# A change to a kernel

A Trainium2 kernel in raw Bass. Each change is traced through the code before it is run; then its result is given, and at the end why.

## The inputs

The reference program's inputs, by name, type and shape:

~~~text
L0_attn_x: float32 [2, 1024, 128]
L0_attn_Wq: float32 [4, 128, 128]
L0_attn_bq: float32 [4, 128]
L0_attn_Wk: float32 [4, 128, 128]
L0_attn_bk: float32 [4, 128]
L0_attn_Wv: float32 [4, 128, 128]
L0_attn_bv: float32 [4, 128]
L0_attn_Wo: float32 [4, 128, 128]
L0_attn_bo: float32 [4, 128]
L0_attn_u_bias: float32 [4, 16, 8]
L0_attn_W1: float32 [4, 512, 128]
L0_attn_b1: float32 [4, 512]
L0_attn_W2: float32 [4, 128, 512]
L0_attn_b2: float32 [4, 128]
L0_attn_ln1_w: float32 [4, 128]
L0_attn_ln1_b: float32 [4, 128]
L0_attn_ln2_w: float32 [4, 128]
L0_attn_ln2_b: float32 [4, 128]
L0_ffn_w_router: float32 [8, 128]
L0_ffn_W1: float32 [8, 512, 128]
L0_ffn_b1: float32 [8, 512]
L0_ffn_W2: float32 [8, 128, 512]
L0_ffn_b2: float32 [8, 128]
L0_ffn_Ws1: float32 [512, 128]
L0_ffn_bs1: float32 [512]
L0_ffn_Ws2: float32 [128, 512]
L0_ffn_bs2: float32 [128]
~~~

## The kernel

This version passes the check below. Parts that the changes do not touch are left out, as marked.

~~~python
import concourse.bass as bass
from concourse import mybir
from contextlib import ExitStack
import numpy as np
F32 = mybir.dt.float32
BF16 = mybir.dt.bfloat16
I32 = mybir.dt.int32
ALU = mybir.AluOpType
ACT = mybir.ActivationFunctionType
AX = mybir.AxisListType
B, S, D = 2, 1024, 128
L, NH, DH = 4, 16, 8
FF, E = 512, 8
P = 128
QT = S // P
BLK = 512
NB = S // BLK
TB = BLK // P
G = 4
NQ = NH // G
FT = FF // P
NT = B * QT
EXPERTS = E + 1
SCALE = float(DH) ** -0.5
MOE_SCALE = 1.0 / float(np.sqrt(1 + 2 / E))
NEG = -3.0e38
EPS_OUT, EPS_LAYER = 1e-5, 1e-6
Q_PARTS = (0, 0, 0, 1, 1, 2)
K_PARTS = (0, 1, 2, 0, 1, 0)
Q_RUNS = ((0, 3, 0), (1, 2, 0), (2, 1, 0))
K_RUNS = ((0, 3, 1), (0, 2, 1), (0, 1, 1))
NP = len(Q_PARTS)
REL = NP * DH
SHIFT = 2 * REL
ROWS = SHIFT + 2
UNITS = [(0, 0), (0, 3), (0, 1), (0, 2), (1, 0), (1, 5), (1, 1), (1, 7), (1, 2), (1, 6), (1, 3), (1, 4)]
CHUNKS = [(1, 0, 256), (3, 0, 512), (4, 0, 512), (5, 0, 512), (0, 0, 128), (2, 0, 384), (5, 512, 256),
          (6, 0, 512), (6, 512, 384), (7, 0, 512), (4, 512, 128), (7, 512, 512)]
NU = len(UNITS)
AHEAD = NU + 3
FIRST_OF = [0, 4]
LAST_OF = [3, NU - 1]
WHOLE = 256
LAG = 2
RING = 4
V_COLS = DH + 1
A_USES, A_ACT, A_DVE = 10, 8, 2
A_POOL, A_SPLIT, A_SUB = 4, 6, 3
D_USES, D_ACT, D_DVE = 16, 12, 4
NEWTON = 3
LN_OPS = 2 * QT + 2 + 4 * NEWTON
VA, VD = 8, 8
D_ROW = (4, 6)
D_CONTEXT, D_WO = (8, 9), (10, 11)
D_STATS, D_AGGR, D_NEWTON, D_CENTRE = (12, 13), 14, 15, (18, 19)
D_ROW2 = (19, 20)
D_TURN = (19, 20)
D_UP, D_GELU = (21, 25), 29
D_DOWN = ((31, 31, 31, 31), (32, 33, 34, 35))
A_STATS, A_AGGR, A_NEWTON, A_CENTRE = (36, 37), 38, 39, (42, 43)
A_BLOCK = (44, 49)
A_HIGH, A_MIDDLE = (2, 4, 4), (4, 6, 6)
A_SUBS = (3, 3, 5)
A_ADDS = (5, 5, 7, 7)
PLACES = A_BLOCK[1] + A_ADDS[-1] + 1
F_ADD, F_STATS, F_AGGR, F_ROOT, F_CENTRE = 40, (42, 43), 44, 45, 46
F_TURN, F_ROUTER, F_CHAIN = (50, 51), 52, 53
ROUTER_STEPS = 5 + 3 * E + 3
F_GATES = (F_CHAIN + ROUTER_STEPS, F_CHAIN + ROUTER_STEPS + 1)
F_B2 = (F_GATES[1] + 1, F_GATES[1] + 2)
F_PLACES = F_B2[1] + 1
UP_AT, GELU_AT, DOWN_AT, ACC_AT = (0, 5, 12, 28), (0, 5, 12, 30), (7, 14, 30, 36), (9, 20, 32, 36)
ORDER = np.arange(P).reshape(NQ, G, DH).transpose(0, 2, 1).reshape(P)
def diagonal(u):
    b, t = UNITS[u]
    return t >= TB * b
def span(u):
    b, t = UNITS[u]
    first = max(0, t - TB * b) * P
    return first, BLK - first
MASKED = [u for u in range(NU) if diagonal(u)]
def build(nc, x_d, wa_d, va_d, wd_d, vd_d, rows_d, wr_d, we_d, be_d, ident_d, identb_d, maskb_d, rot_d, kst_d,
          out_d):
    ctx = ExitStack()
    with ctx:
        def sb(name, shape, dt=F32):
            return ctx.enter_context(nc.sbuf_tensor(name, shape, dt))
        def sem(name):
            return ctx.enter_context(nc.semaphore(name))
        scratch = nc.dram_tensor("split_scratch", [B, 3, 3, D, S], BF16, kind="Internal").ap()
# ... lines 91 to 97 left out
        centred = sb("centred", [P, QT, D])
# ... lines 99 to 114 left out
        stats = sb("stats", [P, NT, 6])
        moments = sb("moments", [P, NT, 2])
        var = sb("var", [P, NT])
        rstd = sb("rstd", [P, NT])
# ... lines 119 to 121 left out
        mask_b = sb("mask_b", [P, P], BF16)
        acc = sb("acc", [P, NT, D])
        we = sb("we", [P, 2, 2 * FF])
        inner = [acc[:, :, :].rearrange("p a b -> p (a b)").rearrange("p (f n) -> p f n", f=FT),
                 we[:, :, :].rearrange("p a b -> p (a b)").rearrange("p (f n) -> p f n", f=FT)]
        k_flat = k_stack[:, :, :, :].rearrange("p s g t -> p (s g t)").bitcast(F32)
        inner_last = [k_flat[:, n * FT * BLK:(n + 1) * FT * BLK].rearrange("p (f n) -> p f n", f=FT)
                      for n in range(NB)]
        x_again = q_stack[:, 0, :, :].rearrange("p g t -> p (g t)").bitcast(F32)\
            .rearrange("p (t c) -> p t c", c=D)
        be = sb("be", [P, EXPERTS, FT])
        b1_now = sb("b1_now", [P, 2, FT])
        gate_now = sb("gate_now", [P, 2, NT])
        wr = sb("wr", [P, E])
        b2_rows = sb("b2_rows", [EXPERTS, D])
        logit = sb("logit", [P, NT, E])
        prob_e = sb("prob_e", [P, NT, E])
        rank = sb("rank", [P, NT, E])
        cmp = sb("cmp", [P, NT, E])
        one_col = sb("one_col", [P, NT])
        gates = sb("gates", [P, NT, EXPERTS])
        gates_e = sb("gates_e", [P, EXPERTS, NT])
        flat = work[:, :, :, :].rearrange("p a b c -> p (a b c)")
        x2_t = flat[:, 0:NT * P]
        gates_t = flat[0:EXPERTS, NT * P:2 * NT * P]
        def bank(name):
            return ctx.enter_context(nc.psum_tensor(name, [P, 512], F32))
        bank_max = [bank("bank_max0"), bank("bank_max1")]
        bank_score = [bank("bank_score0"), bank("bank_score1")]
        bank_pv = [bank("bank_pv0"), bank("bank_pv1")]
        bank_small = bank("bank_small")
        bank_proj = bank("bank_proj")
        const_in = sem("const_in")
        x_in = sem("x_in")
        wa_in, wd_in = sem("wa_in"), sem("wd_in")
        stack_in = [sem(f"stack_in{s}") for s in range(NQ)]
        shift_in = [sem(f"shift_in{s}") for s in range(NQ)]
        split_out = sem("split_out")
        init_done = sem("init_done")
        passed = sem("passed")
        score_ready = sem("score_ready")
        exp_done = sem("exp_done")
        mask_done = sem("mask_done")
        pv_done = sem("pv_done")
        pv_read = sem("pv_read")
        max_ready = sem("max_ready")
        max_done = sem("max_done")
        merged = sem("merged")
        small_ready = sem("small_ready")
# ... lines 171 to 182 left out
        bias_added = sem("bias_added")
        ln_a, ln_d, ln_x = sem("ln_a"), sem("ln_d"), sem("ln_x")
        x_normed = sem("x_normed")
        xt_ready, xt_read = sem("xt_ready"), sem("xt_read")
# ... lines 187 to 195 left out
        def n_score(q, u, g):
            return (q * NU + u) * G + g + 1
        def n_exp(q, u, g):
            return (q * NU + u) * G + g + 1 + 2
        def n_mask(q, u):
            return q * len(MASKED) + MASKED.index(u) + 1
        def n_pv(q, u):
            return q * NU + u + 1 + RING
        def n_pv_read(q, b):
            return q * NB + b + 1 + NB
        def n_max(v, g):
            return v * G + g + 1
        def n_max_done(v, g):
            return v * G + g + 1 + 2
        def n_small(q, k):
            return q * 3 + k + 4
        xv = x_d.rearrange("b (t p) c -> p (b t) c", p=P)
        def load_stacks(sp, H, s):
            b = H[1]
            ch = slice(s * G * DH, (s + 1) * G * DH)
            for what, dst, row, runs in ((0, q_stack, 0, Q_RUNS), (1, q_stack, REL, Q_RUNS),
                                         (2, k_stack, 0, K_RUNS)):
                for first, count, step in runs:
                    parts = scratch[b, first:first + (count if step else 1), what, ch, :]\
                        .rearrange("i (d g) t -> i d (g t)", g=G)
                    n = count * DH
                    sp.dma_start(dst[row:row + n, s, :, :].rearrange("p g t -> p (g t)"),
                                 parts.broadcast_to((count, DH, G * S))).then_inc(stack_in[s], 16)
                    row += n
        N_STACK = 16 * 3 * len(Q_RUNS)
        def load_shift(sp, q, s, par):
            sp.wait_ge(neg_done, q * 2 + 2)
            for i in range(2):
                sp.dma_start(q_stack[SHIFT + i:SHIFT + i + 1, s, :, :].rearrange("o g (t c) -> o (g t) c", c=P),
                             neg_top[:, par, i, :]).then_inc(shift_in[s], 16)
        def store_split(sp, H):
            if not isinstance(H[0], int) or H[0] > 0:
                for s in range(NQ):
                    sp.wait_ge(stack_in[s], (H[0] - 1) * N_STACK + 16)
            for n in range(NB):
                for what, ready in ((0, 0), (1, 2), (2, 1)):
                    sp.wait_ge(a_pool[n], H[0] * A_POOL + 2 + ready + 1)
                    sp.dma_start(scratch[H[1], :, what, :, n * BLK:(n + 1) * BLK].rearrange("a c t -> c a t"),
                                 split[:, n, :, what, :]).then_inc(split_out, 16)
            sp.wait_ge(split_out, (H[0] + 1) * (16 * 3 * NB) + 16)
        def load_a_weights(sp, l):
            if isinstance(l, int):
                w, v = wa_d[l], va_d[l]
            else:
                w = wa_d[bass.ds(l, 1)].rearrange("o p n -> (o p) n")
                v = va_d[bass.ds(l, 1)].rearrange("o p n -> (o p) n")
            sp.dma_start(wa[:, :, :].rearrange("p a n -> p (a n)"), w).then_inc(wa_in, 16)
            sp.dma_start(va[:, 0:VA - 1], v).then_inc(wa_in, 16)
        def load_d_weights(sp, l):
            if isinstance(l, int):
                w, v, r = wd_d[l], vd_d[l], rows_d[l:l + 1]
            else:
                w = wd_d[bass.ds(l, 1)].rearrange("o p n -> (o p) n")
                v = vd_d[bass.ds(l, 1)].rearrange("o p n -> (o p) n")
                r = rows_d[bass.ds(l, 1)]
            sp.dma_start(wo[:, :], w[:, 0:D]).then_inc(wd_in, 16)
            sp.dma_start(w1[:, :], w[:, D:D + FF]).then_inc(wd_in, 16)
            sp.dma_start(w2[:, :, :].rearrange("p a n -> p (a n)"), w[:, D + FF:D + 2 * FF]).then_inc(wd_in, 16)
            sp.dma_start(vd[:, :], v).then_inc(wd_in, 16)
            sp.dma_start(rows[:, :, :].rearrange("p a n -> p (a n)"), r.broadcast_to((P, 2 * D)))\
              .then_inc(wd_in, 16)
        N_WA, N_WD = 32, 80
        def sp_half(sp, H, b, layer, before=True, more=True):
            nxt = (H + 1, 1 - b)
            if more and b == 1:
                for done, count in ((a_act, A_ACT), (a_dve_n, A_DVE), (a_ready, A_USES)):
                    sp.wait_ge(done, (H + 1) * count)
                    sp.sem_inc(passed, 1)
                load_a_weights(sp, layer + 1)
            load_shift(sp, H * NQ + 1, 1, 1)
            if not more:
                sp.wait_ge(score_ready, n_score(H * NQ, NU - 1, G - 1))
                sp.dma_start(x_again, xv).then_inc(x_in, 16)
            load_shift(sp, H * NQ + 2, 2, 0)
            if not more:
                sp.wait_ge(d_dve, H * D_DVE)
                for e in range(2):
                    sp.dma_start(we[:, e, :], we_d[e]).then_inc(we_in[e], 16)
            if more:
                store_split(sp, nxt)
                sp.wait_ge(score_ready, n_score(H * NQ, NU - 1, G - 1))
                load_stacks(sp, nxt, 0)
            load_shift(sp, H * NQ + 3, 3, 1)
            if more:
                sp.wait_ge(score_ready, n_score(H * NQ + 1, NU - 1, G - 1))
                load_stacks(sp, nxt, 1)
                sp.wait_ge(score_ready, n_score(H * NQ + 2, NU - 1, G - 1))
                load_stacks(sp, nxt, 2)
                load_shift(sp, H * NQ + 4, 0, 0)
                sp.wait_ge(score_ready, n_score(H * NQ + 3, NU - 1, G - 1))
                load_stacks(sp, nxt, 3)
            if before and b == 0:
                for done, count in ((d_dve, D_DVE), (d_gelu, NB), (bias_added, 2 * NB)):
                    sp.wait_ge(done, H * count)
                    sp.sem_inc(passed, 1)
                load_d_weights(sp, layer)
        def statistics(dve, chain, base, src, t0, n, eps, stages=(0, 1, 2, 3)):
            for half in range(2):
                if half in stages:
                    for t in range(half * n // 2, (half + 1) * n // 2):
                        nc.vector.bn_stats(stats[:, t, :], src[:, t0 + t, :]).then_inc(chain, 1)
            if 2 in stages:
                dve.wait_ge(chain, base + n)
                dve.sem_inc(passed, 1)
                for t in range(n):
                    nc.vector.bn_aggr(moments[:, t, :], stats[:, t, :]).then_inc(chain, 1)
            if 3 in stages:
                first_root(dve, chain, base, n, eps)
                newton_steps(dve, nc.vector, chain, base, n)
        def first_root(dve, chain, base, n, eps):
            dve.wait_ge(chain, base + 2 * n)
            nc.vector.tensor_scalar(var[:, 0:n], moments[:, 0:n, 1], float(eps), None, ALU.add).then_inc(chain, 1)
            dve.wait_ge(chain, base + 2 * n + 1)
            nc.vector.tensor_scalar(rstd[:, 0:n].bitcast(I32), var[:, 0:n].bitcast(I32), -0.5, float(0x5f3759df),
                                    ALU.mult, ALU.add).then_inc(chain, 1)
        def newton_steps(eng, ops, chain, base, n):
            v, r, w = var[:, 0:n], rstd[:, 0:n], newton[:, 0:n]
            for i in range(NEWTON):
                k = base + 2 * n + 2 + 4 * i
                eng.wait_ge(chain, k)
                ops.tensor_tensor(w, r, r, ALU.mult).then_inc(chain, 1)
                eng.wait_ge(chain, k + 1)
                ops.tensor_tensor(w, w, v, ALU.mult).then_inc(chain, 1)
                eng.wait_ge(chain, k + 2)
                eng.sem_inc(passed, 1)
                ops.tensor_scalar(w, w, -0.5, 1.5, ALU.mult, ALU.add).then_inc(chain, 1)
                eng.wait_ge(chain, k + 3)
                ops.tensor_tensor(r, r, w, ALU.mult).then_inc(chain, 1)
        def centre(dst, src, t, ts):
            return nc.vector.tensor_scalar(dst[:, t, :], src[:, ts, :], moments[:, t, 0:1], rstd[:, t:t + 1],
                                           ALU.subtract, ALU.mult)
        def norm_steps(dve, p, H, b, chain, places, normed):
            stat, aggr, newt, cent = places
            stages = [i for i, at in enumerate((*stat, aggr)) if p == at]
            if stages:
                statistics(dve, chain, H * LN_OPS, h, b * QT, QT, EPS_LAYER, stages)
            if p == newt:
                first_root(dve, chain, H * LN_OPS, QT, EPS_LAYER)
            for n in range(NB):
                if p == cent[n]:
                    if n == 0:
                        dve.wait_ge(chain, (H + 1) * LN_OPS)
                    for t in range(n * TB, (n + 1) * TB):
                        last = centre(centred, h, t, b * QT + t)
                    last.then_inc(normed, 1)
        def a_dve(dve, p, H, b, layer):
            norm_steps(dve, p, H, b, ln_a, (A_STATS, A_AGGR, A_NEWTON, A_CENTRE), a_normed)
            if p == A_NEWTON:
                dve.wait_ge(wa_in, (layer + 1) * N_WA)
                nc.vector.tensor_tensor(va[:, 7:8], va[:, 3:4], va[:, 4:5], ALU.add).then_inc(bias_sum, 1)
                dve.wait_ge(bias_sum, H + 1)
                for n in range(NB):
                    dve.wait_ge(a_pool[n], H * A_POOL + 1)
            for n in range(NB):
                tok = slice(n * BLK, (n + 1) * BLK)
                if p == A_BLOCK[n] + 2:
                    dve.wait_ge(a_act, H * A_ACT + 4 * n + 2)
                    nc.vector.scalar_tensor_tensor(work[:, n, 2, :], work[:, n, 0, :], va[:, 2:3], rot[:, 0, tok],
                                                   ALU.add, ALU.mult).then_inc(a_turned, 1)
                    dve.wait_ge(a_ready, H * A_USES + 5 * n + 3)
                    nc.vector.scalar_tensor_tensor(work[:, n, 3, :], bank_proj[:, :], va[:, 7:8],
                                                   rot[:, 1, tok], ALU.add, ALU.mult).then_inc(a_dve_n, 1)
                for k in range(3):
                    if p != A_BLOCK[n] + A_SUBS[k]:
                        continue
                    if k == 0:
                        dve.wait_ge(a_turned, H * NB + n + 1)
                        dve.wait_ge(a_dve_n, H * A_DVE + n + 1)
                        out, y, op = work[:, n, 2, :], work[:, n, 3, :], ALU.add
                    else:
                        what, src = PARTS[k - 1]
                        dve.wait_ge(a_split[n], H * A_SPLIT + k)
                        out, y, op = work[:, n, src, :], split[:, n, 0, what, :], ALU.subtract
                    nc.vector.tensor_tensor(out, out, y, op).then_inc(a_sub[n], 1)
        def a_pe(pe, p, H, b, layer, first=False):
            for n in range(NB):
# ... lines 377 to 395 left out
                else:
                    for t in range(TB):
                        tt = n * TB + t
                        last = nc.tensor.matmul(bank_proj[:, t * P:(t + 1) * P], xn_t[:, tt * P:(tt + 1) * P],
                                                wa[:, 3, :], start=True, stop=True)
                last.then_inc(a_ready, 1)
        PARTS = ((0, 0), (2, 1), (1, 2))
        def a_act_steps(act, p, H, b, layer):
# ... lines 404 to 456 left out
        def d_pe(pe, p, H, b, layer, last_half=False):
            for n in range(NB):
                tok = slice(n * TB, (n + 1) * TB)
                if p == D_CONTEXT[n]:
# ... lines 461 to 469 left out
                    for t in range(TB):
                        last = nc.tensor.transpose(bank_proj[:, t * P:(t + 1) * P],
                                                   context[:, n * TB + t, :, :].rearrange("p h d -> p (h d)"),
                                                   ident[:, :])
                    last.then_inc(d_ready, 1)
                if p == D_WO[n]:
                    pe.wait_ge(d_act, H * D_ACT + NB)
                    if n:
                        pe.wait_ge(d_dve, H * D_DVE + n)
                    for t in range(TB):
                        tt = n * TB + t
                        last = nc.tensor.matmul(bank_proj[:, t * P:(t + 1) * P], d_t[:, tt * P:(tt + 1) * P],
                                                wo[:, :], start=True, stop=True)
                    last.then_inc(d_ready, 1)
                if p == D_TURN[n]:
                    pe.wait_ge(d_normed, H * NB + n + 1)
# ... lines 486 to 489 left out
                    for t in range(TB):
                        last = nc.tensor.transpose(bank_proj[:, t * P:(t + 1) * P], centred[:, n * TB + t, :],
                                                   ident[:, :])
                    last.then_inc(d_ready, 1)
                f = p - D_UP[n]
                if 0 <= f < FT:
# ... lines 496 to 498 left out
                for t in range(TB):
# ... lines 500 to 508 left out
                    if t == TB - 1:
                        last.then_inc(d_ready, 1)
        def d_act_steps(act, p, H, b, layer, last_half=False):
            values_in = inner_last if last_half else inner
# ... lines 513 to 533 left out
            def add_in(n):
                dst = h[:, b * QT + n * TB:b * QT + (n + 1) * TB, :]
                nc.vector.tensor_tensor(dst, dst, bank_proj[:, :].rearrange("p (t c) -> p t c", t=TB), ALU.add)\
                  .then_inc(d_dve, 1)
# ... lines 538 to 566 left out
        def slot_of(v_rel):
            quad, c = divmod(v_rel, NU)
            return quad % NQ, quad % 2, c
        def pe_pass1(pe, H, v_rel):
            s, par, c = slot_of(v_rel)
            qt, k0, n = CHUNKS[c]
            v = H * (NQ * NU) + v_rel
            if c == 0:
                pe.wait_ge(stack_in[s], (H + v_rel // NU // NQ + 1) * N_STACK + 16)
            return [(g, qt, k0, n, v, s) for g in range(G)]
        def pe_pass1_one(pe, item):
            g, qt, k0, n, v, s = item
            pe.wait_ge(max_done, n_max_done(v, g) - 2)
            has_diagonal = k0 + n == (qt + 1) * P
            mm = nc.tensor.matmul(bank_max[g % 2][:, 0:n], q_stack[0:SHIFT, s, g, qt * P:(qt + 1) * P],
                                  k_stack[0:SHIFT, s, g, k0:k0 + n], start=True, stop=not has_diagonal)
            if has_diagonal:
                mm = nc.tensor.matmul(bank_max[g % 2][:, n - P:n], ident_b[:, :], mask_b[:, :],
                                      start=False, stop=True)
            mm.then_inc(max_ready, 1)
        def dve_pass1(dve, H, v_rel, midway=None):
            s, par, c = slot_of(v_rel)
            qt, k0, n = CHUNKS[c]
            v = H * (NQ * NU) + v_rel
            dst = top if k0 == 0 else top2
            for g in range(G):
                dve.wait_ge(max_ready, n_max(v, g))
                nc.vector.reduce_max(dst[:, par, g, qt:qt + 1], bank_max[g % 2][:, 0:n], AX.X).then_inc(max_done, 1)
                if g == 1 and midway:
                    midway()
            if c == NU - 1:
                dve.wait_ge(max_done, n_max_done(v, G - 1))
                nc.vector.tensor_tensor(top[:, par, :, TB:QT], top[:, par, :, TB:QT], top2[:, par, :, TB:QT], ALU.max)\
                  .then_inc(merged, 1)
        def pe_top(pe, q, par, small):
            pe.wait_ge(merged, q + 1)
            if small is not None:
                pe.wait_ge(small_read, small - 1)
            nc.tensor.transpose(bank_small[0:G * QT, 0:P], top[:, par, :, :].rearrange("p g t -> p (g t)"),
                                ident[:, :]).then_inc(small_ready, 1)
        def dve_top(dve, q, par, s, small):
            dve.wait_ge(small_ready, small)
            if q is not None:
                dve.wait_ge(neg_done, q * 2)
            dst = neg_top[:, par, :, :]
            nc.vector.tensor_scalar(dst[:, 0, :], bank_small[0:G * QT, 0:P], -1.0, None, ALU.mult).then_inc(neg_done, 1)
            qq = 0 if q is None else q
            dve.wait_ge(neg_done, qq * 2 + 1)
            nc.vector.scalar_tensor_tensor(dst[:, 1, :], bank_small[0:G * QT, 0:P], -1.0, dst[:, 0, :], ALU.mult,
                                           ALU.subtract).then_inc(neg_done, 1)
            dve.wait_ge(neg_done, qq * 2 + 2)
            dve.sem_inc(small_read, 1)
        def pe_scores(pe, H, s, u):
            b, t = UNITS[u]
            first, n = span(u)
            q = H * NQ + s
            if u == 0:
                pe.wait_ge(shift_in[s], (H + 1) * 32 + (16 if s == NQ - 1 else 0))
            return [(q, s, u, g, t, b * BLK + first, n) for g in range(G)]
        def pe_score_one(pe, item):
            q, s, u, g, t, q0, n = item
            pe.wait_ge(exp_done, n_exp(q, u, g) - 2)
            nc.tensor.matmul(bank_score[g % 2][:, 0:n], k_stack[0:ROWS, s, g, t * P:(t + 1) * P],
                             q_stack[0:ROWS, s, g, q0:q0 + n], start=True, stop=True).then_inc(score_ready, 1)
        def act_exps(act, H, s, u, midway):
            first, n = span(u)
            q = H * NQ + s
            act.wait_ge(pv_done, n_pv(q, u) - RING)
            for g in range(G):
                act.wait_ge(score_ready, n_score(q, u, g))
                nc.scalar.activation(probs[:, u % RING, g, 0:n], bank_score[g % 2][:, 0:n], ACT.Exp, scale=SCALE)\
                  .then_inc(exp_done, 1)
                if g == 1:
                    midway()
        def pool_mask(pool, H, s, u):
            q = H * NQ + s
            pool.wait_ge(exp_done, n_exp(q, u, G - 1))
            pool.sem_inc(passed, 1)
            tile = probs[:, u % RING, :, 0:P]
            nc.gpsimd.affine_select(out=tile, in_=tile, compare_op=ALU.is_ge, fill=0.0, base=0,
                                    pattern=[[0, G], [1, P]], channel_multiplier=-1).then_inc(mask_done, 1)
        def pe_pv(pe, q, b, s, u, halves=(0, 1)):
# ... lines 649 to 651 left out
            if 0 in halves and cut or 1 in halves and not cut:
# ... lines 653 to 656 left out
                if u == FIRST_OF[blk]:
                    pe.wait_ge(pv_read, n_pv_read(q - 1, blk))
            for i, (lo, hi) in enumerate(((0, cut), (cut, n))):
                if i not in halves or lo == hi:
                    continue
                for g in range(G):
                    last = nc.tensor.matmul(bank_pv[blk][32 * g:32 * g + V_COLS, first + lo:first + hi],
                                            values[:, b, t, s * G + g, :], probs[:, u % RING, g, lo:hi],
                                            start=u == FIRST_OF[blk] and lo == 0,
                                            stop=u == LAST_OF[blk] and hi == n)
                if i == 1:
                    last.then_inc(pv_done, 1)
        def act_pv_out(act, q, blk):
            act.wait_ge(pv_done, n_pv(q, LAST_OF[blk]))
            act.wait_ge(small_ready, n_small(q - 1, 2 * blk))
            nc.scalar.activation(context_raw[:, blk, :], bank_pv[blk][:, :], ACT.Copy).then_inc(pv_read, 1)
        def pe_tail(pe, q, blk, before):
            pe.wait_ge(pv_read, n_pv_read(q, blk))
            pe.wait_ge(small_read, before)
            for t in range(TB):
                last = nc.tensor.transpose(bank_small[:, t * P:(t + 1) * P], context_raw[:, blk, t * P:(t + 1) * P],
                                           ident[:, :])
            last.then_inc(small_ready, 1)
        def dve_tail(dve, q, s, blk, ready):
            dve.wait_ge(small_ready, ready)
            got = bank_small[:, :].rearrange("p (t g c) -> p t g c", t=TB, g=G)
            nc.vector.reciprocal(rden[:, :, :], got[:, :, :, DH]).then_inc(rden_done, 1)
            dve.wait_ge(rden_done, q * NB + blk + 1)
            nc.vector.tensor_tensor(context[:, blk * TB:(blk + 1) * TB, s * G:(s + 1) * G, :], got[:, :, :, 0:DH],
                                    rden[:, :, :].unsqueeze(3).broadcast_to((P, TB, G, DH)), ALU.mult)\
              .then_inc(small_read, 1)
        N_X = 2 * NT + 2 + 4 * NEWTON + NT
        def f_pe(pe, p, fb):
            def last_of(products):
                for last in products:
                    pass
                return last
            for n in range(NB):
                tiles = [(t, fb * QT + n * TB + t) for t in range(TB)]
                if p == F_TURN[n]:
                    pe.wait_ge(x_normed, NB * fb + n + 1)
                    if n:
                        pe.wait_ge(xt_read, NB * fb + n)
                    last_of(nc.tensor.transpose(bank_proj[:, t * P:(t + 1) * P], acc[:, tt, :], ident[:, :])
                            for t, tt in tiles).then_inc(xt_ready, 1)
                if p == F_GATES[n]:
                    pe.wait_ge(router, (fb + 1) * ROUTER_STEPS)
                    if n:
                        pe.wait_ge(gates_read, NB * fb + n)
                    last_of(nc.tensor.transpose(bank_proj[0:EXPERTS, t * P:(t + 1) * P], gates[:, tt, :],
                                                ident[:, :]) for t, tt in tiles).then_inc(gates_ready, 1)
                if p == F_B2[n]:
                    pe.wait_ge(gates_read, NB * (fb + 1))
                    if n:
                        pe.wait_ge(b2_read, NB * fb + n)
                    last_of(nc.tensor.matmul(bank_proj[:, t * P:(t + 1) * P], gates_t[:, tt * P:(tt + 1) * P],
                                             b2_rows[:, :], start=True, stop=True)
                            for t, tt in tiles).then_inc(b2_ready, 1)
            if p == F_ROUTER:
                pe.wait_ge(xt_read, NB * (fb + 1))
                last_of(nc.tensor.matmul(bank_proj[:, t * E:(t + 1) * E],
                                         x2_t[:, (fb * QT + t) * P:(fb * QT + t + 1) * P], wr[:, :],
                                         start=True, stop=True) for t in range(QT)).then_inc(router_done, 1)
# ... lines 720 to 730 left out
                    act.wait_ge(gates_ready, m + 1)
                    nc.scalar.activation(gates_t[:, blk], bank_proj[0:EXPERTS, :], ACT.Copy).then_inc(gates_read, 1)
                if p == F_B2[n]:
                    act.wait_ge(b2_ready, m + 1)
                    nc.scalar.activation(acc[:, m * TB:(m + 1) * TB, :],
                                         bank_proj[:, :].rearrange("p (t c) -> p t c", t=TB), ACT.Copy)\
                      .then_inc(b2_read, 1)
            if p == F_CHAIN + 2:
                act.wait_ge(router, fb * ROUTER_STEPS + 2)
                mine = slice(fb * QT, (fb + 1) * QT)
                nc.scalar.activation(prob_e[:, mine, :], logit[:, mine, :], ACT.Exp).then_inc(router_exp, 1)
        def f_dve(dve, p, fb):
            base = N_X + fb * (1 + LN_OPS)
            mine = slice(fb * QT, (fb + 1) * QT)
            if p == F_ADD:
                dve.wait_ge(x_in, 32)
                dve.wait_ge(d_dve, (LAST + fb) * D_DVE)
                nc.vector.tensor_tensor(h[:, mine, :], h[:, mine, :], x_again[:, mine, :], ALU.add).then_inc(ln_x, 1)
            if p == F_STATS[0]:
                dve.wait_ge(ln_x, base + 1)
            stages = [i for i, at in enumerate((*F_STATS, F_AGGR, F_ROOT)) if p == at]
            if stages:
                statistics(dve, ln_x, base + 1, h, fb * QT, QT, EPS_OUT, stages)
            if 0 <= p - F_CENTRE < 4:
                if p == F_CENTRE:
                    dve.wait_ge(ln_x, base + 1 + LN_OPS)
                for t in range(2 * (p - F_CENTRE), 2 * (p - F_CENTRE) + 2):
                    last = nc.vector.tensor_scalar(acc[:, fb * QT + t, :], h[:, fb * QT + t, :],
                                                   moments[:, t, 0:1], rstd[:, t:t + 1], ALU.subtract, ALU.mult)
                if (p - F_CENTRE) % 2:
                    last.then_inc(x_normed, 1)
            k = p - F_CHAIN
            if 0 <= k < ROUTER_STEPS:
# ... lines 764 to 770 left out
        def router_step(k, mine):
# ... lines 772 to 776 left out
            if k == 1:
                return nc.vector.tensor_tensor(logit[:, mine, :], got, wide, ALU.subtract)
            if k == 2:
                return nc.vector.tensor_reduce(one_col[:, mine], pr, AX.X, ALU.add)
# ... lines 781 to 803 left out
        FIRST_TILES = [(0, 0), (0, 1), (1, 0), (1, 1), (0, 2), (0, 3), (1, 2), (1, 3)]
        def up(pe, k, par, n):
            for f in range(FT):
                pe.wait_ge(gelu_done, k * FT + f + 1)
                nc.tensor.matmul(up_banks[f][:, :], we[:, par, f * P:(f + 1) * P],
                                 x2_t[:, n * BLK:(n + 1) * BLK], start=True, stop=True).then_inc(up_ready, 1)
        def gelu(act, k, par, n):
            act.wait_ge(down_ready, k + 1)
            for f in range(FT):
                act.wait_ge(up_ready, k * FT + f + 1)
                nc.scalar.activation(probs[:, 2 + n % 2, f, :], up_banks[f][:, :], ACT.Gelu_apprx_tanh,
                                     bias=b1_now[:, par, f:f + 1]).then_inc(gelu_done, 1)
        def down(pe, k, par, n):
            pe.wait_ge(gelu_done, k * FT + FT + 4)
            pe.wait_ge(acc_done, k + 1)
            for t in range(TB):
                for f in range(FT):
                    last = nc.tensor.matmul(down_banks[n % 2][:, t * P:(t + 1) * P],
                                            probs[:, 2 + n % 2, f, t * P:(t + 1) * P],
                                            we[:, par, FF + f * D:FF + (f + 1) * D],
                                            start=f == 0, stop=f == FT - 1)
            last.then_inc(down_ready, 1)
        def add_up(dve, k, par, n):
            dve.wait_ge(down_ready, k + 3)
            for t in range(TB):
                tt = n * TB + t
                last = nc.vector.scalar_tensor_tensor(acc[:, tt, :], down_banks[n % 2][:, t * P:(t + 1) * P],
                                                      gate_now[:, par, tt:tt + 1], acc[:, tt, :], ALU.mult, ALU.add)
            last.then_inc(acc_done, 1)
        RAW0, TAIL0, TOP, RAW1, TAIL1 = 6, 8, 9, 2, 3
        def v_exists(more, v_rel):
            return more or v_rel < NQ * NU
        def pe_half(pe, H, b, layers, before=True, more=True):
            def place(p):
                if before:
                    d_pe(pe, p, H - 1, 1 - b, layers[0])
                if more:
                    a_pe(pe, p, H + 1, 1 - b, layers[2])
                else:
                    f_pe(pe, p, 0)
# ... lines 844 to 849 left out
                    def pv(half):
                        if u >= LAG:
                            pe_pv(pe, q, b, s, u - LAG, half)
                        elif s > 0 or before:
                            pe_pv(pe, q - 1, b if s else 1 - b, (s - 1) % NQ, u - LAG + NU, half)
# ... lines 855 to 876 left out
        def act_half(act, H, b, layers, before=True, more=True):
            def place(p):
                if before:
                    d_act_steps(act, p, H - 1, 1 - b, layers[0])
                if more:
                    a_act_steps(act, p, H + 1, 1 - b, layers[2])
                else:
                    f_act(act, p, 0)
# ... lines 885 to 893 left out
        def dve_half(dve, H, b, layers, before=True, more=True):
            def place(p):
                if before:
                    d_dve_steps(dve, p, H - 1, 1 - b)
                if more:
                    a_dve(dve, p, H + 1, 1 - b, layers[2])
                else:
                    f_dve(dve, p, 0)
            for s in range(NQ):
                for u in range(NU):
# ... lines 904 to 909 left out
                    if u == TAIL0:
                        dve_tail(dve, q, s, 0, n_small(q, 0))
                    if u == TOP and (more or s < NQ - 1):
                        dve.wait_ge(shift_in[(s - 1) % NQ], (H + 1) * 32 if s > 0 else H * 32 + 16)
                        dve_top(dve, q + 1, (s + 1) % 2, (s + 1) % NQ, n_small(q, 1))
                    if u == TAIL1 and (s > 0 or before):
                        dve_tail(dve, q - 1, (s - 1) % NQ, 1, n_small(q - 1, 2))
                    place(2 * (s * NU + u) + 1)
        def pool_half(pool, H, b, layers, before=True, more=True):
            def place(p):
                if before:
                    d_pool_steps(pool, p, H - 1, 1 - b, layers[0])
                if more:
                    a_pool_steps(pool, p, H + 1, 1 - b)
            for s in range(NQ):
                for u in range(NU):
                    place(2 * (s * NU + u))
                    if diagonal(u):
                        pool_mask(pool, H, s, u)
                    place(2 * (s * NU + u) + 1)
        def run_halves(eng, half):
            half(eng, 0, 0, (0, 0, 0), before=False)
            with eng.Fori(0, L - 1) as l:
                half(eng, l * 2 + 1, 1, (l, l, l + 1))
                half(eng, l * 2 + 2, 0, (l, l + 1, l + 1))
            half(eng, 2 * L - 1, 1, (L - 1, L - 1, L - 1), more=False)
        LAST = 2 * L - 1
        LAST_Q = 2 * L * NQ - 1
        INIT = 5
        N_CONST = 16 * (7 + NQ * G)
        WE = 2 * FF
        block = ctx.enter_context(nc.Block())
        @block.sync
        def _(sp):
            sp.dma_start(h[:, :, :], xv).then_inc(x_in, 16)
            load_a_weights(sp, 0)
            sp.sem_inc(split_out, 16)
            for s in range(NQ):
                sp.sem_inc(stack_in[s], 16)
            sp.sem_inc(shift_in[NQ - 1], 16)
            for dst, src in ((ident[:, :], ident_d), (ident_b[:, :], identb_d), (mask_b[:, :], maskb_d),
                             (rot[:, :, :], rot_d), (wr[:, :], wr_d), (b2_rows[:, :], be_d[:, 0:D]),
                             (be[:, :, :], be_d[:, D:D + FF].rearrange("e (p f) -> p e f", p=P))):
                sp.dma_start(dst, src).then_inc(const_in, 16)
            for s in range(NQ):
                for g in range(G):
                    sp.dma_start(k_stack[REL:ROWS, s, g, :], kst_d).then_inc(const_in, 16)
            load_d_weights(sp, 0)
            store_split(sp, (0, 0))
            for s in range(NQ):
                load_stacks(sp, (0, 0), s)
            load_shift(sp, 0, 0, 0)
            def half(sp, H, b, layers, before=True, more=True):
                sp_half(sp, H, b, layers[1], before, more)
            run_halves(sp, half)
            for e, tiles in ((0, 6), (1, 8)):
                sp.wait_ge(down_ready, tiles + 2)
                sp.dma_start(we[:, e, :], we_d[e + 2]).then_inc(we_in[e], 16)
            with sp.Fori(1, E // 2 - 1) as i:
                for par in range(2):
                    sp.wait_ge(down_ready, (i * 2 + par + 1) * (NB * B) + 2)
                    sp.sem_inc(passed, 1)
                    sp.dma_start(we[:, par, :], we_d[bass.ds(i * 2 + par + 2, 1)].rearrange("o p n -> (o p) n"))\
                      .then_inc(we_in[par], 16)
            sp.wait_ge(down_ready, (E - 1) * (NB * B) + 2)
            sp.dma_start(we[:, 0, :], we_d[E]).then_inc(we_in[0], 16)
            sp.wait_ge(finished, 1)
            sp.dma_start(out_d.rearrange("b (t p) c -> p (b t) c", p=P), acc[:, :, :]).then_inc(out_done, 16)
            sp.wait_ge(out_done, 16)
        @block.gpsimd
        def _(pool):
            for n in range(NB):
                pool.sem_inc(a_pool[n], 1)
            for p in range(PLACES):
                a_pool_steps(pool, p, 0, 0)
            run_halves(pool, pool_half)
            for p in range(DOWN_AT[-1] + 1):
                d_pool_steps(pool, p, LAST, 1, L - 1)
        @block.scalar
        def _(act):
            act.sem_inc(exp_done, 2)
            act.sem_inc(pv_read, 2)
            for p in range(PLACES):
                a_act_steps(act, p, 0, 0, 0)
            run_halves(act, act_half)
            act_pv_out(act, LAST_Q, 1)
            act.sem_inc(gelu_done, 4)
            act.wait_ge(gate_copied, 2)
            for p in range(DOWN_AT[-1] + 1):
                d_act_steps(act, p, LAST, 1, L - 1, last_half=True)
                for k in range(4):
                    if p == GELU_AT[k]:
                        gelu(act, k, *FIRST_TILES[k])
            for p in range(F_GATES[0]):
                f_act(act, p, 1)
            for k in range(4, 8):
                gelu(act, k, *FIRST_TILES[k])
            for p in range(F_GATES[0], F_PLACES):
                f_act(act, p, 1)
            def expert(e, par):
                for n in range(NB * B):
                    gelu(act, e * 4 + n, par, n)
            with act.Fori(1, E // 2) as i:
                for par in range(2):
                    act.wait_ge(gate_copied, i * 2 + par + 1)
                    expert(i * 2 + par, par)
            act.wait_ge(gate_copied, E + 1)
            expert(E, 0)
        @block.tensor
        def _(pe):
            pe.sem_inc(pv_done, RING)
            pe.sem_inc(small_ready, 2)
            pe.wait_ge(const_in, N_CONST)
            pe.wait_ge(init_done, INIT)
            for p in range(PLACES):
                a_pe(pe, p, 0, 0, 0, first=True)
            for v in range(AHEAD):
                for item in pe_pass1(pe, 0, v):
                    pe_pass1_one(pe, item)
                if v == NU - 1:
                    pe_top(pe, 0, 0, None)
            run_halves(pe, pe_half)
            for u in range(NU - LAG, NU):
                pe_pv(pe, LAST_Q, 1, NQ - 1, u)
            pe.sem_inc(down_ready, 2)
            for par in range(2):
                pe.wait_ge(we_in[par], 16)
            pe_tail(pe, LAST_Q, 1, n_small(LAST_Q, 2) - 2)
            for p in range(DOWN_AT[-1] + 1):
                d_pe(pe, p, LAST, 1, L - 1, last_half=True)
                for k in range(4):
                    if p == UP_AT[k]:
                        up(pe, k, *FIRST_TILES[k])
                    if p == DOWN_AT[k]:
                        down(pe, k, *FIRST_TILES[k])
            for p in range(F_GATES[0]):
                f_pe(pe, p, 1)
            up(pe, 4, *FIRST_TILES[4])
            for k in range(5, 8):
                up(pe, k, *FIRST_TILES[k])
                if k < 7:
                    down(pe, k - 1, *FIRST_TILES[k - 1])
            for p in range(F_GATES[0], F_PLACES):
                f_pe(pe, p, 1)
            for k in range(6, 8):
                down(pe, k, *FIRST_TILES[k])
            def expert(e, par, arrived):
                pe.wait_ge(we_in[par], arrived)
                up(pe, e * 4, par, 0)
                for n in range(1, NB * B):
                    up(pe, e * 4 + n, par, n)
                    down(pe, e * 4 + n - 1, par, n - 1)
                down(pe, e * 4 + NB * B - 1, par, NB * B - 1)
            with pe.Fori(1, E // 2) as i:
                for par in range(2):
                    expert(i * 2 + par, par, i * 16 + 16)
            expert(E, 0, 16 * (E // 2 + 1))
        @block.vector
        def _(dve):
            nc.vector.memset(values[:, :, :, :, DH:V_COLS], 1.0).then_inc(init_done, 1)
            for b in bank_pv:
                nc.vector.memset(b[:, :], 0.0).then_inc(init_done, 1)
            nc.vector.memset(gates[:, :, E:E + 1], 1.0).then_inc(init_done, 1)
            nc.vector.memset(gates_e[:, E, :], 1.0).then_inc(init_done, 1)
            dve.sem_inc(max_done, 2)
            dve.sem_inc(small_read, 2)
            dve.wait_ge(x_in, 16)
            statistics(dve, ln_x, 0, h, 0, NT, EPS_OUT)
            n_x = LN_OPS + 2 * QT
            dve.wait_ge(ln_x, n_x)
            for t in range(NT):
                centre(h, h, t, t).then_inc(ln_x, 1)
            dve.wait_ge(ln_x, n_x + NT)
            dve.wait_ge(const_in, N_CONST)
            for p in range(PLACES):
                a_dve(dve, p, 0, 0, 0)
            for v in range(AHEAD):
                dve_pass1(dve, 0, v)
                if v == NU - 1:
                    dve_top(dve, None, 0, 0, 3)
            run_halves(dve, dve_half)
            dve.wait_ge(router, ROUTER_STEPS)
            for e in range(2):
                nc.vector.tensor_copy(b1_now[:, e, :].unsqueeze(1), be[:, e:e + 1, :])
                nc.vector.tensor_copy(gate_now[:, e, 0:QT].unsqueeze(1), gates_e[:, e:e + 1, 0:QT])\
                  .then_inc(gate_copied, 1)
            dve_tail(dve, LAST_Q, NQ - 1, 1, n_small(LAST_Q, 2) - 1)
            dve.sem_inc(acc_done, 2)
            dve.wait_ge(gate_copied, 2)
            dve.wait_ge(b2_read, NB)
            for p in range(DOWN_AT[-1] + 1):
                d_dve_steps(dve, p, LAST, 1)
# ... lines 1102 to 1107 left out
            for e in range(2):
                nc.vector.tensor_copy(gate_now[:, e, QT:NT].unsqueeze(1), gates_e[:, e:e + 1, QT:NT])\
                  .then_inc(gates_late, 1)
            dve.wait_ge(gates_late, 2)
# ... lines 1112 to 1114 left out
            def expert(e, par):
                for n in range(NB * B):
                    add_up(dve, e * 4 + n, par, n)
            def take_gates(e, par, at):
                nc.vector.tensor_copy(b1_now[:, par, :].unsqueeze(1), be[:, at, :])
                nc.vector.tensor_copy(gate_now[:, par, :].unsqueeze(1), gates_e[:, at, :]).then_inc(gate_copied, 1)
                dve.wait_ge(gate_copied, e + 1)
            with dve.Fori(1, E // 2) as i:
# ... lines 1123 to 1131 left out
def bf16_bits(a):
    b = np.ascontiguousarray(a, np.float32).view(np.uint32)
    return ((b + np.uint32(0x7fff) + ((b >> 16) & np.uint32(1))) >> 16).astype(np.uint16)
def rounded(a):
    return (bf16_bits(a).astype(np.uint32) << 16).view(np.float32)
# ... lines 1137 to 1153 left out
def kernel(**inp):
# ... lines 1155 to 1157 left out
    A = {k[8:]: v for k, v in a.items() if k.startswith("L0_attn_")}
    M = {k[7:]: v for k, v in a.items() if k.startswith("L0_ffn_")}
# ... lines 1160 to 1175 left out
    be = np.concatenate([b2, np.swapaxes(b1, 1, 2).reshape(EXPERTS, FF)], axis=1)
# ... lines 1177 to 1181 left out
    for name, v in given.items():
        v = np.ascontiguousarray(v)
        arrays[f"in_{name}"] = v
        ap = nc.dram_tensor(f"in_{name}", v.shape, mybir.dt.from_np(v.dtype), kind="ExternalInput").ap()
        args.append(ap.bitcast(BF16) if v.dtype == np.uint16 else ap)
    args.append(nc.dram_tensor("out", (B, S, D), F32, kind="ExternalOutput").ap())
# ... lines 1188 to 1191 left out
~~~

## The check

Each version is built for the chip and then run in the instruction-level simulator with its race detector on. The run must end, and the outputs must be finite and agree with the reference within bounds. A version can fail by a data race, a semaphore race, a deadlock, NaN or inf, wrong values, a read of memory that it has not written, or a refusal by the build. The simulator fills memory that was never written with NaN and refuses most reads of bytes that still belong to an earlier tile.

## Change 1, to the kernel above

~~~diff
--- before.py
+++ after.py
@@ -52,12 +52,12 @@
 VA, VD = 8, 8
 D_ROW = (4, 6)
 D_CONTEXT, D_WO = (8, 9), (10, 11)
-D_STATS, D_AGGR, D_NEWTON, D_CENTRE = (12, 13), 14, 15, (18, 19)
+D_STATS, D_AGGR, D_NEWTON, D_CENTRE = (11, 13), 14, 15, ((18, 18), (19, 19))
 D_ROW2 = (19, 20)
 D_TURN = (19, 20)
 D_UP, D_GELU = (21, 25), 29
 D_DOWN = ((31, 31, 31, 31), (32, 33, 34, 35))
-A_STATS, A_AGGR, A_NEWTON, A_CENTRE = (36, 37), 38, 39, (42, 43)
+A_STATS, A_AGGR, A_NEWTON, A_CENTRE = (33, 36), 38, 39, ((42, 43), (44, 45))
 A_BLOCK = (44, 49)
 A_HIGH, A_MIDDLE = (2, 4, 4), (4, 6, 6)
 A_SUBS = (3, 3, 5)
@@ -331,18 +331,24 @@
                                            ALU.subtract, ALU.mult)
         def norm_steps(dve, p, H, b, chain, places, normed):
             stat, aggr, newt, cent = places
-            stages = [i for i, at in enumerate((*stat, aggr)) if p == at]
-            if stages:
-                statistics(dve, chain, H * LN_OPS, h, b * QT, QT, EPS_LAYER, stages)
+            for n in range(NB):
+                for j in range(2):
+                    if p == stat[n] + j:
+                        for t in range(n * TB + 2 * j, n * TB + 2 * j + 2):
+                            nc.vector.bn_stats(stats[:, t, :], h[:, b * QT + t, :]).then_inc(chain, 1)
+            if p == aggr:
+                statistics(dve, chain, H * LN_OPS, h, b * QT, QT, EPS_LAYER, (2,))
             if p == newt:
                 first_root(dve, chain, H * LN_OPS, QT, EPS_LAYER)
             for n in range(NB):
-                if p == cent[n]:
-                    if n == 0:
-                        dve.wait_ge(chain, (H + 1) * LN_OPS)
-                    for t in range(n * TB, (n + 1) * TB):
-                        last = centre(centred, h, t, b * QT + t)
-                    last.then_inc(normed, 1)
+                for j in range(2):
+                    if p == cent[n][j]:
+                        if n == 0 and j == 0:
+                            dve.wait_ge(chain, (H + 1) * LN_OPS)
+                        for t in range(n * TB + 2 * j, n * TB + 2 * j + 2):
+                            last = centre(centred, h, t, b * QT + t)
+                        if j == 1:
+                            last.then_inc(normed, 1)
         def a_dve(dve, p, H, b, layer):
             norm_steps(dve, p, H, b, ln_a, (A_STATS, A_AGGR, A_NEWTON, A_CENTRE), a_normed)
             if p == A_NEWTON:
@@ -685,7 +691,7 @@
             nc.vector.tensor_tensor(context[:, blk * TB:(blk + 1) * TB, s * G:(s + 1) * G, :], got[:, :, :, 0:DH],
                                     rden[:, :, :].unsqueeze(3).broadcast_to((P, TB, G, DH)), ALU.mult)\
               .then_inc(small_read, 1)
-        N_X = 2 * NT + 2 + 4 * NEWTON + NT
+        N_X = B * (LN_OPS + QT)
         def f_pe(pe, p, fb):
             def last_of(products):
                 for last in products:
@@ -743,7 +749,7 @@
             base = N_X + fb * (1 + LN_OPS)
             mine = slice(fb * QT, (fb + 1) * QT)
             if p == F_ADD:
-                dve.wait_ge(x_in, 32)
+                dve.wait_ge(x_in, 48)
                 dve.wait_ge(d_dve, (LAST + fb) * D_DVE)
                 nc.vector.tensor_tensor(h[:, mine, :], h[:, mine, :], x_again[:, mine, :], ALU.add).then_inc(ln_x, 1)
             if p == F_STATS[0]:
@@ -941,7 +947,7 @@
         block = ctx.enter_context(nc.Block())
         @block.sync
         def _(sp):
-            sp.dma_start(h[:, :, :], xv).then_inc(x_in, 16)
+            sp.dma_start(h[:, 0:QT, :], xv[:, 0:QT, :]).then_inc(x_in, 16)
             load_a_weights(sp, 0)
             sp.sem_inc(split_out, 16)
             for s in range(NQ):
@@ -954,6 +960,7 @@
             for s in range(NQ):
                 for g in range(G):
                     sp.dma_start(k_stack[REL:ROWS, s, g, :], kst_d).then_inc(const_in, 16)
+            sp.dma_start(h[:, QT:NT, :], xv[:, QT:NT, :]).then_inc(x_in, 16)
             load_d_weights(sp, 0)
             store_split(sp, (0, 0))
             for s in range(NQ):
@@ -1073,16 +1080,20 @@
             nc.vector.memset(gates_e[:, E, :], 1.0).then_inc(init_done, 1)
             dve.sem_inc(max_done, 2)
             dve.sem_inc(small_read, 2)
-            dve.wait_ge(x_in, 16)
-            statistics(dve, ln_x, 0, h, 0, NT, EPS_OUT)
-            n_x = LN_OPS + 2 * QT
-            dve.wait_ge(ln_x, n_x)
-            for t in range(NT):
-                centre(h, h, t, t).then_inc(ln_x, 1)
-            dve.wait_ge(ln_x, n_x + NT)
+            def norm_input(b):
+                base = b * (LN_OPS + QT)
+                dve.wait_ge(x_in, 16 * (b + 1))
+                statistics(dve, ln_x, base, h, b * QT, QT, EPS_OUT)
+                dve.wait_ge(ln_x, base + LN_OPS)
+                for t in range(QT):
+                    nc.vector.tensor_scalar(h[:, b * QT + t, :], h[:, b * QT + t, :], moments[:, t, 0:1],
+                                            rstd[:, t:t + 1], ALU.subtract, ALU.mult).then_inc(ln_x, 1)
+                dve.wait_ge(ln_x, base + LN_OPS + QT)
+            norm_input(0)
             dve.wait_ge(const_in, N_CONST)
             for p in range(PLACES):
                 a_dve(dve, p, 0, 0, 0)
+            norm_input(1)
             for v in range(AHEAD):
                 dve_pass1(dve, 0, v)
                 if v == NU - 1:
~~~

### Trace

1. Hunks in order.
 - Constants: D_STATS becomes (11, 13), A_STATS (33, 36), and both CENTRE entries become pairs of pairs.
 - norm_steps: bn_stats is split into two tiles per place. Aggregation is called with stages (2,), and centring is split the same way. It touches stats, moments, h, centred, ln_a/ln_d and a_normed/d_normed.
 - N_X becomes B * (LN_OPS + QT).
 - F_ADD waits x_in for 48.
 - SP: the one load of h becomes two, rows 0:QT first and QT:NT after the constants, both incrementing x_in.
 - Vector prologue: one normalisation over NT tiles becomes norm_input(0) and norm_input(1), the second after the first a_dve pass.

2. Does every tile still get its bn_stats once?
 - For D, n=0 runs at p=11 (tiles 0,1) and p=12 (tiles 2,3). n=1 runs at p=13 (4,5) and p=14 (6,7).
 - D_AGGR is 14, and its call comes after the bn_stats block in the code. Stage 2 waits `base + n` = H*30+8, which is eight increments.
 - For A the places are 33, 34, 36, 37, then aggregation at 38.
 - LN_OPS = 16+2+12 = 30 is unchanged, because bn_stats gives 8, bn_aggr 8, the root 2 and Newton 12. The counts agree.

3. Is h final when the earlier statistics read it?
 - add_in(n) increments d_dve, and its place of issue and the waits before the statistics are in the left-out lines of d_dve_steps.
 - The last printed D_DOWN place is 35 for block 1 and 31 for block 0. DOWN_AT[-1]+1 = 37 places are run in the tail, so p=36 is included.
 - place() calls d_dve_steps before a_dve, so at p=36 the d work is traced first.
 - Whether a wait on d_dve stands between add_in and bn_stats cannot be read here. This stays undecided.

4. Centring.
 - D: p=18 runs j=0 and j=1 for n=0, the wait (H+1)*30 comes at j=0, and the increment comes after tile 3. p=19 does tiles 4..7.
 - A: 42 and 43 centre block 0 with the increment at 43. 44 and 45 centre block 1 with the increment at 45.
 - A_BLOCK is (44, 49), so each increment still precedes its block's place. a_dve's own first wait on block results is at 46, after 45 on the same queue. There is no cycle in the printed lines.
 - The increment is on the last of four operations of one in-order Vector queue. The Trainium skill describes ScalarE and VectorE queues as strict FIFO, so the earlier tiles are covered.

5. Could the A statistics at 33 overwrite stats still needed by D? D's bn_aggr at 14 reads stats, and first_root at 15 waits `base + 2 * n` on the same chain. All eight aggregations are finished before p=33.

6. Counts on ln_x.
 - norm_input(0) has base 0: 30 operations, a wait for 30, eight centring operations, a wait for 38.
 - norm_input(1) has base 38: stage 2 waits 46, first_root waits 54 and 55, Newton starts at k = 56, then the waits are 68 and 76.
 - N_X = 2*(30+8) = 76 and f_dve's base starts there. For fb=0, F_ADD makes 77 and the later waits are base+1 onwards. The ladder is consistent.

7. Is h batch 1 normalised before use?
 - The first a_dve uses b=0, tiles 0..7. The printed reader of batch 1 is a_dve(H+1=1, b=1) inside half 0, after norm_input(1) and its wait for 76 on the same engine.
 - stats, moments, var and rstd are reused. The H=0 chain was awaited to 30 on ln_a at p=42, and the centring reads of moments and rstd stand earlier on the Vector queue, with a_turned, a_dve_n and a_sub traffic between.
 - The operands of the in-place tensor_scalar are the same kind as in centre(). These buffers hold up.

8. The x_in values. What can satisfy `dve.wait_ge(x_in, 16 * (b + 1))` with b=0?
 - SP issues `sp.dma_start(h[:, 0:QT, :], xv[:, 0:QT, :]).then_inc(x_in, 16)`.
 - It then issues two weight loads, plain sem_inc calls, seven constant loads, and NQ*G = 16 loads of kst_d.
 - It then issues `sp.dma_start(h[:, QT:NT, :], xv[:, QT:NT, :]).then_inc(x_in, 16)`.
 - Is there any sp.wait_ge between the two? None is in those lines. The first SP wait is inside store_split, after both.

9. So both transfers can be in flight on x_in.
 - The Trainium skill's DMA page states that a DMA's 16 counts up to sixteen separate +1 writes from engines that finish independently. Two DMAs in flight sharing one semaphore let a wait pass before the first has landed. It also says completion is not FIFO per issuing engine.
 - Example: 15 engines of the first load and one engine of the second have posted, so x_in = 16. norm_input(0)'s bn_stats then reads tiles 0..7 while the last engine's partitions of h are unwritten.
 - Does distance close it? The 25 loads between are on the same queue but increment wa_in and const_in. The Vector engine waits const_in only after norm_input(0), and SP never waits for x_in. Nothing orders the second load's increments after the first's sixteenth.

10. Comparison with the other waits on shared DMA semaphores.
 - const_in is awaited only at its full N_CONST. wa_in is awaited at 32 per layer, and its next load follows passed waits. shift_in, and stack_in in pe_pass1, are awaited at totals.
 - In the old code x_in had 16 from the h load, and x_again's 16 came in the last half, long after the wait for 16 had been consumed through dependencies.
 - The wait for 32 (b=1) is a total: 16+16, with the third load far later. The wait for 48 is a total too. Only the wait for 16 is ambiguous.

11. Weighing. The ladder of counts, the split centring and the buffer reuse check out on the printed lines. The spacing of d_dve waits is unseen and is left aside. The wait for 16 on x_in can be met by increments of either of two unordered DMAs, on the first Vector wait of the kernel, whichever schedule is run. It comes before anything else questionable. A stale read of h would follow from it, but the ambiguous wait itself is what the detector should name first. The forecast is a semaphore race. The remaining doubt is whether the detector takes same-queue DMAs as ordered.

Verdict before the run: it fails with a semaphore race (chance of passing: 17 in 100).

### Result

The version failed with a semaphore race.

~~~text
SemaphoreRace: SP (I-84) increments semaphore 101:x_in from 16 to 32 and is not ordered after DVE (I-15209)'s wait for it >= 16, which can be met by SP (I-52) (incremented it to 16) and also by this update: on hardware the wait may pass after either.
~~~

## Trying a fix

Step 9 found it: I-52 is the load of `h[:, 0:QT, :]`, I-84 that of `h[:, QT:NT, :]`, and DVE's I-15209 is `norm_input(0)`'s wait for 16. The later increments must follow the first sixteen; one SP wait supplies that and keeps both loads and every total.

~~~diff
--- before.py
+++ after.py
@@ -961,4 +961,5 @@
                 for g in range(G):
                     sp.dma_start(k_stack[REL:ROWS, s, g, :], kst_d).then_inc(const_in, 16)
+            sp.wait_ge(x_in, 16)
             sp.dma_start(h[:, QT:NT, :], xv[:, QT:NT, :]).then_inc(x_in, 16)
             load_d_weights(sp, 0)
~~~

SP now issues the second load only after the first has posted all sixteen increments, so 16 means the first half of `h` has landed. The first load waits for nothing, so no cycle arises, and totals 32 and 48 stay. What may still show is a fault hidden behind this one: statistics at `D_STATS` 11 or `A_STATS` 33 may lack a wait on `add_in`, whose call and waits are left out. That is the main remaining doubt. Chance of passing: 76 in 100.

The patched version passed the check.

The pass confirms the cause; the patched version was not run on a chip. The patch cures the fault but adds more order than needed: the second load of `h` and SP's work behind it wait for the first, giving up that overlap. "must follow the first sixteen" is too strong: increments ordered after the Vector wait, or a semaphore for each half, would also serve. The forecast's doubt about `add_in` was a guess at left-out lines; no fault showed there.

## Why change 1 failed

By the Trainium skill's DMA page, a DMA's 16 is up to sixteen independent completions, and a second DMA's early ones can fill the first one's count. Before the change one load carried all of `h`, and the `x_again` load came after a `score_ready` wait that depends on the normalised input. A chip could read rows of `h` that have not landed (not run).

The trace in hindsight. The forecast was right, and steps 8 and 9 decided it; both hold. Step 8's list gives 2+7+16 = 25 loads between, as step 9 says, and step 6's ladder 38, 46, 54, 55, 56, 68, 76 recounts correctly. Step 3 stayed open on left-out lines of d_dve_steps. The patched version keeps those places and the split statistics, so the check found no fault there. The doubt in step 11, whether same-queue DMAs count as ordered, is settled: the checker does not accept issue order here.

To carry over. When one load is split into two that increment the same semaphore, check each wait that counts only the first part: the second part's increments must be ordered after that wait, or after the increments that it counts. Other loads issued between them on the same queue do not order their completions.
